# Prologue reordered: rotation tables transposed early, negations, low parts and second duplication moved to the vector engine

A Trainium2 kernel in raw Bass, reviewed for correctness before it was run.

## The reference

~~~python
import numpy as np
import jax
import jax.numpy as jnp
def _softmax(x, axis=-1):
    return jax.nn.softmax(x, axis=axis)
def _gelu(x):
    return jax.nn.gelu(x, approximate=True)
def _silu(x):
    return jax.nn.silu(x)
def _sigmoid(x):
    return jax.nn.sigmoid(x)
def _layernorm(x, axis=-1, eps=1e-05):
    m = jnp.mean(x, axis=axis, keepdims=True)
    v = jnp.var(x, axis=axis, keepdims=True)
    return (x - m) / jnp.sqrt(v + eps)
def _scatter_add(tgt, idx, src, axis=0):
    return tgt.at[idx].add(src)
def _segment_sum(src, seg, n):
    return jax.ops.segment_sum(src, seg, n)
kernel_name = 'mk_cond_resid_d1_seqx_r2_8d1098'
def setup_inputs(seed: int=0):
    np.random.seed(seed)
    _w = jnp.asarray
    def _rec_inputs():
        import jax
        import jax.numpy as jnp
        _rk = jax.random.key(seed)
        x = -0.0003929 + 0.9999 * jax.random.normal(jax.random.fold_in(_rk, 1), (64, 128, 2048), jnp.float32)
        _lenS = 128 - jax.random.randint(jax.random.fold_in(_rk, 7), (64,), 0, max(1, 128 // 4) + 1, jnp.int32)
        _lenS2 = 128 - jax.random.randint(jax.random.fold_in(_rk, 8), (64,), 0, max(1, 128 // 4) + 1, jnp.int32)
        itok_B_8_3872 = jax.random.randint(jax.random.fold_in(_rk, 11), (64,), 8, 3873, jnp.int32)
        return (x, itok_B_8_3872)
    x, itok_B_8_3872 = _rec_inputs()
    def _L0_cond_setup():
        import math
        import jax, jax.numpy as jnp
        import numpy as np
        H, N, B, L = (128, 64, 16, 2048)
        DT_MIN, DT_MAX = (0.001, 0.1)
        def _get_kernel(log_dt, C, log_A_real, A_imag, length):
            Cc = C[..., 0] + 1j * C[..., 1]
            dt = jnp.exp(log_dt)
            A = -jnp.exp(log_A_real) + 1j * A_imag
            dtA = A * dt[:, None]
            P = dtA[:, :, None] * jnp.arange(length, dtype=jnp.float32)
            Cs = Cc * (jnp.exp(dtA) - 1.0) / A
            K = 2.0 * jnp.einsum('hn,hnl->hl', Cs, jnp.exp(P)).real
            return K
        key = jax.random.key(seed)
        ks = jax.random.split(key, 6)
        u = jax.random.normal(ks[0], (B, H, L), dtype=jnp.float32)
        length = jax.random.randint(ks[1], (B,), 0, L)
        log_dt = jax.random.uniform(ks[2], (H,), dtype=jnp.float32) * (math.log(DT_MAX) - math.log(DT_MIN)) + math.log(DT_MIN)
        C = jax.random.normal(ks[3], (H, N, 2), dtype=jnp.float32)
        log_A_real = jnp.log(0.5 * jnp.ones((H, N), dtype=jnp.float32))
        A_imag = math.pi * jnp.broadcast_to(jnp.arange(N, dtype=jnp.float32), (H, N))
        D = jax.random.normal(ks[4], (H,), dtype=jnp.float32)
        return {'u': u, 'length': length, 'log_dt': log_dt, 'C': C, 'log_A_real': log_A_real, 'A_imag': A_imag, 'D': D}
    _L0_cond_all = _L0_cond_setup()
    _L0_cond_in = {k: v for k, v in _L0_cond_all.items() if k in ('log_dt', 'C', 'log_A_real', 'A_imag', 'D')}
    del _L0_cond_all
    return {'x': x, 'itok_B_8_3872': itok_B_8_3872, 'L0_cond_log_dt': _L0_cond_in['log_dt'], 'L0_cond_C': _L0_cond_in['C'], 'L0_cond_log_A_real': _L0_cond_in['log_A_real'], 'L0_cond_A_imag': _L0_cond_in['A_imag'], 'L0_cond_D': _L0_cond_in['D']}
def reference(x, itok_B_8_3872, L0_cond_log_dt, L0_cond_C, L0_cond_log_A_real, L0_cond_A_imag, L0_cond_D):
    import jax
    import jax.numpy as jnp
    def _L0_cond_ref(u, length, log_dt, C, log_A_real, A_imag, D):
        import math
        import jax, jax.numpy as jnp
        import numpy as np
        H, N, B, L = (128, 64, 16, 2048)
        DT_MIN, DT_MAX = (0.001, 0.1)
        def _get_kernel(log_dt, C, log_A_real, A_imag, length):
            Cc = C[..., 0] + 1j * C[..., 1]
            dt = jnp.exp(log_dt)
            A = -jnp.exp(log_A_real) + 1j * A_imag
            dtA = A * dt[:, None]
            P = dtA[:, :, None] * jnp.arange(length, dtype=jnp.float32)
            Cs = Cc * (jnp.exp(dtA) - 1.0) / A
            K = 2.0 * jnp.einsum('hn,hnl->hl', Cs, jnp.exp(P)).real
            return K
        Bq, Hq, Lq = u.shape
        mask = (jnp.arange(Lq) < length[:, None]).astype(u.dtype)
        u_m = u * mask[:, None, :]
        kernel = _get_kernel(log_dt, C, log_A_real, A_imag, Lq)
        n = 2 * Lq
        k_f = jnp.fft.rfft(kernel, n=n)
        u_f = jnp.fft.rfft(u_m, n=n)
        y = jnp.fft.irfft(u_f * k_f, n=n)[..., :Lq]
        y = y + u_m * D[:, None]
        return y * mask[:, None, :]
    x = x + _L0_cond_ref(x, itok_B_8_3872, L0_cond_log_dt, L0_cond_C, L0_cond_log_A_real, L0_cond_A_imag, L0_cond_D)
    return x
_drawn_inputs = setup_inputs
def setup_inputs(seed=0):
    import zlib
    import numpy as np
    out = dict(_drawn_inputs(seed))
    spreads = {'L0_cond_log_A_real': (-0.6931471824645996, 0.2)}
    factors = {}
    for name, (base, spread) in spreads.items():
        noise = np.random.default_rng([zlib.crc32(name.encode()), seed]).standard_normal(out[name].shape)
        drawn = base * np.exp(spread * noise) if base else spread * noise
        out[name] = jnp.asarray(drawn.astype(out[name].dtype))
    for name, factor in factors.items():
        out[name] = (out[name] * factor).astype(out[name].dtype)
    return out
~~~

## The kernel before

This version passed the check below.

~~~python
import math
from contextlib import ExitStack
import concourse.bass as bass
from concourse import mybir
ALU = mybir.AluOpType
ACT = mybir.ActivationFunctionType
F32 = mybir.dt.float32
F32R = mybir.dt.float32r
I32 = mybir.dt.int32
B, H, L, N = 64, 128, 2048, 64
P = 128
BLK = 128
CHUNK = 2 * BLK
HALF = L // 2
CPH = HALF // CHUNK
NC = 2 * CPH
SQ = 16
SLOTS = 6
GROUPS = H // SLOTS
KROW = 384
PAD = BLK - 1
POWERS = [2 ** k for k in range(11)]
NPOW = len(POWERS)
ZCOLS = [(1, 7), (2, 6), (3, 5), (5, 8)]
HOPS = [(1, 7, 1), (1, 6, 2), (0, 4, 4)]
BANKS = 6
STEPS = [("Y1", 8), ("Y1", 12), ("bsel", 8), ("bsel", 12), ("Y1", 0), ("Y1", 4), ("B1", 8), ("B1", 12), ("B2", 8),
         ("B2", 12), ("Y2", 0), ("Y2", 4), ("Y2", 8), ("Y2", 12), ("X1", 8), ("X2", 8), ("X1", 12), ("X2", 12),
         ("bsel", 0), ("bsel", 4), ("B1", 0), ("B1", 4), ("B2", 0), ("B2", 4), ("X1", 0), ("X2", 0), ("X1", 4), ("X2", 4),
         ("K", 0), ("K", 4), ("K", 8), ("K", 12), ("R", 0), ("R", 4), ("R", 8)]
T_K = STEPS.index(("K", 0))
T_R = STEPS.index(("R", 0))
T_END = len(STEPS)
WARM = 32
BY_VECTOR = [20, 21, 22, 25, 27, 33]
def s4d_kernel(nc, x, length, log_dt, C, log_A_real, A_imag, D, out):
    ctx = ExitStack()
    with ctx:
        def sb(name, shape, dt=F32):
            return ctx.enter_context(nc.sbuf_tensor(name, shape, dt))
        def sem(name):
            return ctx.enter_context(nc.semaphore(name))
        krows = nc.dram_tensor("krows", [H, KROW], F32)
        prm = sb("prm", [P, 1 + N])
        cin = sb("cin", [P, 2 * N])
        aim = sb("aim", [P, N])
        dall = sb("dall", [P, H])
        dsel = sb("dsel", [P, 1])
        ilen = sb("ilen", [P, 1], I32)
        flen = sb("flen", [P, 1])
        ex0 = sb("ex0", [P, 1 + N])
        wide = sb("wide", [P, 3 * NPOW * N])
        em1 = sb("em1", [P, N])
        cs = sb("cs", [P, 7, N])
        lre_ = sb("lre", [P, NPOW * N])
        NY = sb("NY", [P, SQ, 3, N])
        NR = sb("NR", [P, 3, 2, 3, N])
        ksb = sb("ksb", [P, SQ, P])
        ident = sb("ident", [P, P])
        dmask = sb("dmask", [P, N])
        W1 = sb("W1", [P, 2, H, SQ])
        W2 = sb("W2", [P, 2, H, SQ])
        B1 = sb("B1", [P, 1, H, SQ])
        B2 = sb("B2", [P, 1, H, SQ])
        q1 = sb("q1", [P, NPOW * N])
        q2 = sb("q2", [P, NPOW * N])
        q3 = sb("q3", [P, NPOW * N])
        q4 = sb("q4", [P, NPOW * N])
        RV = sb("RV", [P, H, 12])
        bsel = sb("bsel", [P, H, SQ])
        zpad = sb("zpad", [P, PAD + 2])
        mask = sb("mask", [P, HALF], I32)
        xall = sb("xall", [P, SLOTS, HALF])
        xs = [xall[:, i, :] for i in range(SLOTS)]
        room = sb("room", [P, 8, NC * B])
        uhi = [[sb(f"uhi{i}{p}", [P, NC * B], F32R) for p in range(2)] for i in range(2)]
        ulo = [[sb(f"ulo{i}{p}", [P, NC * B], F32R) for p in range(2)] for i in range(2)]
        uod = [sb("uod0", [P, NC * B]), room[:, 4]]
        zhi = [sb(f"zhi{i}", [P, NC * B], F32R) for i in range(2)]
        zlo = [sb(f"zlo{i}", [P, NC * B], F32R) for i in range(2)]
        ehi = [sb(f"ehi{i}", [P, 2 * P], F32R) for i in range(2)]
        elo = [sb(f"elo{i}", [P, 2 * P], F32R) for i in range(2)]
        rot = [sb(f"rot{i}", [P, 12, N], F32R) for i in range(2)]
        tw1, tw2 = (room[:, i].rearrange("p (a b c) -> p a b c", a=2, b=SQ) for i in (5, 6))
        pf = [sb("pf0", [P, 2, CHUNK]), room[:, 7].rearrange("p (a q) -> p a q", a=2)]
        fhi = [sb(f"fhi{i}", [P, CHUNK], F32R) for i in range(2)]
        flo = [sb(f"flo{i}", [P, CHUNK], F32R) for i in range(2)]
        traw = [sb(f"traw{i}", [P, CHUNK]) for i in range(2)]
        thi = [sb(f"thi{i}", [P, CHUNK], F32R) for i in range(2)]
        tlo = [sb(f"tlo{i}", [P, CHUNK], F32R) for i in range(2)]
        npn = NPOW * N
        def view(t, a=0):
            return t[:, a:a + npn].rearrange("p (k n) -> p k n", n=N)
        ta, tb, tc_, arg = q1[:, 0:npn], q2[:, 0:npn], q3[:, 0:npn], view(q4)
        mag, lre = view(W1[:].rearrange("p a h i -> p (a h i)")), view(lre_[:])
        NB = room[:].rearrange("p s t -> p (s t)").rearrange("p (i c n) -> p i c n", i=SQ, n=N)
        NX = xall[:, 3:SLOTS, :].rearrange("p s t -> p (s t)").rearrange("p (i c n) -> p i c n", i=SQ, n=N)
        flatb = bsel[:].rearrange("p h i -> p (h i)")
        sn, sh = view(flatb), view(flatb, npn)
        ang, lim = view(wide), view(wide, npn)
        ti = wide[:, 2 * npn:3 * npn].bitcast(I32)
        def bank(name):
            return ctx.enter_context(nc.psum_tensor(name, [P, 512], F32))
        xt = [bank("xt_even"), bank("xt_odd")]
        vb = [bank(f"v{i}") for i in range(2)]
        yb = [[bank(f"y{i}{k}") for k in range(2)] for i in range(2)]
        pro = [vb[0], vb[1], yb[0][0], yb[0][1], yb[1][0], yb[1][1]]
        l1r, norm, g_re, g_im, t1, t2, t3 = (cs[:, i, :] for i in range(7))
        ar, ai = ex0[:, 1:1 + N], aim[:]
        mexp = q4[:, 0:6 * N]
        s_prm = sem("s_prm")
        s_len = sem("s_len")
        s_pool0 = sem("s_pool0")
        s_dve = sem("s_dve")
        s_gp = sem("s_gp")
        s_ang = sem("s_ang")
        s_sin = sem("s_sin")
        s_lam = sem("s_lam")
        s_ex0 = sem("s_ex0")
        s_norm = sem("s_norm")
        s_g = sem("s_g")
        s_nb = sem("s_nb")
        s_ny = sem("s_ny")
        s_nx = sem("s_nx")
        s_yneg = sem("s_yneg")
        s_xneg = sem("s_xneg")
        s_bdup = sem("s_bdup")
        s_rlo = sem("s_rlo")
        s_fill = [sem(f"s_fill{b}") for b in range(BANKS)]
        s_free = [sem(f"s_free{b}") for b in range(BANKS)]
        s_rhi = sem("s_rhi")
        s_kfin = sem("s_kfin")
        s_xini = sem("s_xini")
        s_gpa = sem("s_gpa")
        s_kz = sem("s_kz")
        s_kd = sem("s_kd")
        s_x = [sem(f"s_x{i}") for i in range(SLOTS)]
        s_out = [sem(f"s_out{i}") for i in range(SLOTS)]
        s_t = [sem(f"s_t{i}") for i in range(2)]
        s_tr = sem("s_tr")
        s_et = sem("s_et")
        s_in = sem("s_in")
        s_l = sem("s_l")
        s_intra = sem("s_intra")
        s_y = sem("s_y")
        s_uhi = [sem(f"s_uhi{p}") for p in range(2)]
        s_ulo = [sem(f"s_ulo{p}") for p in range(2)]
        s_uod = sem("s_uod")
        s_zhi = sem("s_zhi")
        s_zlo = sem("s_zlo")
        s_ehi = sem("s_ehi")
        s_elo = sem("s_elo")
        s_fhi = sem("s_fhi")
        s_flo = sem("s_flo")
        s_thi = sem("s_thi")
        s_tlo = sem("s_tlo")
        s_pred = sem("s_pred")
        s_pf = sem("s_pf")
        s_r = sem("s_r")
        x_v = x.rearrange("b h (m f t) -> h f b m t", f=2, t=CHUNK)
        o_v = out.rearrange("b h (m f t) -> h f b m t", f=2, t=CHUNK)
        def groups(eng, body):
            for j in range(SLOTS):
                body(0, j)
            with eng.Fori(1, GROUPS - 1) as g:
                for j in range(SLOTS):
                    body(g, j)
            for h in range((GROUPS - 1) * SLOTS, H):
                body(h // SLOTS, h % SLOTS)
        def e_bank(j):
            return yb[(j + 1) % 2][1][:, 0:2 * P]
        def on(g, j, d):
            return g + (j + d) // SLOTS, (j + d) % SLOTS
        def chan(g, j):
            return g * SLOTS + j
        def exists(g, j, d):
            return not isinstance(g, int) or 0 <= chan(g, j) + d < H
        def double(eng, link, table, re, im, first, ua, ub, done):
            for k in range(4):
                m = 2 ** k
                old, new = slice(SQ - m, SQ), slice(SQ - 2 * m, SQ - m)
                c, s = (t[:, first + k, :].unsqueeze(1).broadcast_to([P, m, N]) for t in (lre, lim))
                a, b = (t[:, 0:N * m].rearrange("p (m n) -> p m n", m=m) for t in (ua, ub))
                eng.tensor_tensor(a, table[:, old, re], c, ALU.mult)
                link(eng.tensor_tensor(b, table[:, old, im], s, ALU.mult))
                link(eng.tensor_tensor(table[:, new, re], a, b, ALU.subtract))
                eng.tensor_tensor(a, table[:, old, im], c, ALU.mult)
                link(eng.tensor_tensor(b, table[:, old, re], s, ALU.mult))
                ins = eng.tensor_tensor(table[:, new, im], a, b, ALU.add)
                if k < 2:
                    link(ins)
                else:
                    ins.then_inc(done, 1)
                    eng.wait_ge(done, k - 1)
        def filled(eng, t):
            eng.wait_ge(s_fill[t % BANKS], t // BANKS + 1)
        def four(t):
            return pro[t % BANKS][:].rearrange("p (i h) -> p i h", h=H)
        def place(t):
            table, i = STEPS[t]
            if table == "K":
                return ksb[:, i:i + 4, :]
            whole = {"Y1": W1[:, 1], "Y2": W2[:, 1], "X1": W1[:, 0], "X2": W2[:, 0], "B1": B1[:, 0], "B2": B2[:, 0],
                     "bsel": bsel[:], "R": RV[:]}[table]
            return whole[:, :, i:i + 4].rearrange("p h i -> p i h")
        block = ctx.enter_context(nc.Block())
        @block.sync
        def _(sp):
            sp.dma_start(prm[:, 0:1], log_dt.rearrange("(h a) -> h a", a=1)).then_inc(s_prm, 16)
            sp.dma_start(prm[:, 1:1 + N], log_A_real).then_inc(s_prm, 16)
            sp.dma_start(cin[:], C.rearrange("h n c -> h (n c)")).then_inc(s_prm, 16)
            sp.dma_start(aim[:], A_imag).then_inc(s_prm, 16)
            sp.dma_start(dall[:], D.rearrange("(a h) -> a h", a=1).broadcast_to([P, H])).then_inc(s_len, 16)
            for f in range(2):
                sp.dma_start(ilen[f * B:(f + 1) * B, :], length.rearrange("(b a) -> b a", a=1)).then_inc(s_len, 16)
            def load_x(g, j):
                for f in range(2):
                    sp.dma_start(xs[j][f * B:(f + 1) * B, :].rearrange("p (m t) -> p m t", t=CHUNK),
                                 x_v[chan(g, j), f]).then_inc(s_x[j], 16)
            def store(g, j):
                for f in range(2):
                    sp.dma_start(o_v[chan(g, j), f],
                                 xs[j][f * B:(f + 1) * B, :].rearrange("p (m t) -> p m t", t=CHUNK)).then_inc(s_out[j], 16)
            def load_t(g, j):
                src = bass.AP(krows.ap().tensor, chan(g, j) * KROW, [[1, P], [1, CHUNK]])
                sp.dma_start(traw[j % 2][:], src).then_inc(s_t[j % 2], 16)
            for j in range(3):
                load_x(0, j)
            sp.wait_ge(s_pool0, 1)
            sp.dma_start(krows.ap()[:, CHUNK:CHUNK + PAD], zpad[:, 0:PAD]).then_inc(s_kz, 16)
            sp.wait_ge(s_kfin, 1)
            for c in range(8):
                dst = bass.AP(krows.ap().tensor, c * KROW, [[SQ, SQ], [8 * KROW, SQ], [1, SQ]])
                sp.dma_start(dst, ksb[c * SQ:(c + 1) * SQ, :, c * SQ:(c + 1) * SQ]).then_inc(s_kd, 16)
            sp.wait_ge(s_kz, 16)
            sp.wait_ge(s_kd, 16 * 8)
            for j in range(2):
                load_t(0, j)
            def slot(g, j):
                h = chan(g, j)
                if exists(g, j, 3):
                    if exists(g, j, -3):
                        sp.wait_ge(s_out[(j + 3) % SLOTS], 32 * on(g, j, 3)[0])
                    load_x(*on(g, j, 3))
                if exists(g, j, 2):
                    sp.wait_ge(s_intra, h + 1)
                    load_t(*on(g, j, 2))
                if exists(g, j, -1):
                    sp.wait_ge(s_pred, 2 * h)
                    store(*on(g, j, -1))
            filled(sp, T_K - 1)
            groups(sp, slot)
            sp.wait_ge(s_pred, 2 * H)
            store((H - 1) // SLOTS, (H - 1) % SLOTS)
            for j in range(SLOTS):
                sp.wait_ge(s_out[j], 32 * len(range(j, H, SLOTS)))
        @block.gpsimd
        def _(pool):
            done = [0]
            def link(ins):
                done[0] += 1
                ins.then_inc(s_gp, 1)
                pool.wait_ge(s_gp, done[0])
            link(pool.memset(zpad[:], 0.0))
            link(pool.memset(ident[:], 0.0))
            link(pool.affine_select(out=ident[:], in_=ident[:], compare_op=ALU.not_equal, fill=1.0, base=0,
                                    pattern=[[-1, P]], channel_multiplier=1))
            link(pool.tensor_tensor(dmask[:], ident[:, 0:N], ident[:, N:2 * N], ALU.add))
            link(pool.iota(mask[0:B, :], pattern=[[2 * CHUNK, CPH], [1, CHUNK]], base=0, channel_multiplier=0))
            link(pool.iota(mask[B:P, :], pattern=[[2 * CHUNK, CPH], [1, CHUNK]], base=CHUNK, channel_multiplier=0))
            pool.engine_nop().then_inc(s_pool0, 1)
            pool.wait_ge(s_ex0, 1)
            pool.wait_ge(s_prm, 16 * 4)
            c_re = cin[:].rearrange("p (n c) -> p c n", c=2)[:, 0, :]
            c_im = cin[:].rearrange("p (n c) -> p c n", c=2)[:, 1, :]
            pool.tensor_tensor(t1, ar, ar, ALU.mult)
            link(pool.tensor_tensor(t2, ai, ai, ALU.mult))
            pool.tensor_tensor(norm, t1, t2, ALU.add).then_inc(s_norm, 1)
            link(pool.tensor_tensor(t3, c_im, ai, ALU.mult))
            link(pool.tensor_tensor(g_re, c_re, ar, ALU.mult))
            link(pool.tensor_tensor(g_re, t3, g_re, ALU.subtract))
            link(pool.tensor_tensor(t3, c_im, ar, ALU.mult))
            link(pool.tensor_tensor(g_im, c_re, ai, ALU.mult))
            link(pool.tensor_tensor(g_im, g_im, t3, ALU.add))
            pool.wait_ge(s_norm, 2)
            pool.tensor_tensor(g_re, g_re, norm, ALU.mult).then_inc(s_g, 1)
            pool.tensor_tensor(g_im, g_im, norm, ALU.mult).then_inc(s_g, 1)
            pool.memset(NB[:, SQ - 1, 1, :], 1.0)
            link(pool.memset(NB[:, SQ - 1, 2, :], 0.0))
            pool.wait_ge(s_lam, 1)
            double(pool, link, NB, 1, 2, 0, q3, q4, s_nb)
            pool.wait_ge(s_rhi, 3)
            for plane, src in ((0, lim), (1, lre)):
                pool.tensor_tensor(NR[:, :, 1, plane, :], src[:, 8:11, :], NR[:, :, 0, plane, :],
                                   ALU.subtract).then_inc(s_rlo, 1)
            pool.tensor_tensor(NR[:, :, 1, 2, :], NR[:, :, 0, 0, :], lim[:, 8:11, :], ALU.subtract).then_inc(s_rlo, 1)
            for t in range(T_K - BANKS, T_K):
                pool.wait_ge(s_free[t % BANKS], t // BANKS + 1)
            def channel(g, j):
                h, k = chan(g, j), j % 2
                if exists(g, j, -2):
                    pool.wait_ge(s_et, h - 1)
                    pool.wait_ge(s_flo, h - 1)
                w1 = W1[:, :, h].unsqueeze(3).broadcast_to([P, 2, SQ, SQ])
                w2 = W2[:, :, h].unsqueeze(3).broadcast_to([P, 2, SQ, SQ])
                b1 = B1[:, 0, h].unsqueeze(1).unsqueeze(1).broadcast_to([P, 2, SQ, SQ])
                b2 = B2[:, 0, h].unsqueeze(1).unsqueeze(1).broadcast_to([P, 2, SQ, SQ])
                if exists(g, j, -1):
                    pool.wait_ge(s_pf, h)
                pool.tensor_tensor(tw1[:], w1, b1, ALU.mult).then_inc(s_gpa, 1)
                pool.tensor_tensor(tw2[:], w2, b2, ALU.mult).then_inc(s_gpa, 1)
                pool.wait_ge(s_gpa, 2 * h + 2)
                pool.tensor_tensor(pf[k][:], tw1[:].rearrange("p a b c -> p a (b c)"),
                                   tw2[:].rearrange("p a b c -> p a (b c)"), ALU.subtract).then_inc(s_pf, 1)
                if exists(g, j, -2):
                    pool.wait_ge(s_l, 3 * h - 3)
                if not exists(g, j, -1):
                    for t in range(T_R, T_END):
                        pool.wait_ge(s_free[t % BANKS], t // BANKS + 1)
                pool.tensor_tensor(rot[k][:], dmask[:].unsqueeze(1).broadcast_to([P, 12, N]),
                                   RV[:, h].unsqueeze(2).broadcast_to([P, 12, N]), ALU.mult).then_inc(s_r, 1)
            groups(pool, channel)
        @block.scalar
        def _(act):
            def copy(dst, src):
                return act.activation(dst, src, ACT.Copy)
            def x_high(g, j, par):
                act.wait_ge(s_tr, 2 * chan(g, j) + 1 + par)
                copy(uhi[j % 2][par][:], xt[par][:]).then_inc(s_uhi[par], 1)
            x_high(0, 0, 0)
            x_high(0, 0, 1)
            act.wait_ge(s_ang, 1)
            flat = ang.rearrange("p k n -> p (k n)")
            act.activation(sn.rearrange("p k n -> p (k n)"), flat, ACT.Sin)
            act.activation(sh.rearrange("p k n -> p (k n)"), flat, ACT.Sin, scale=0.5).then_inc(s_sin, 1)
            act.wait_ge(s_lam, 1)
            copy(NX[:, SQ - 1, 0, :], lre[:, 0, :])
            copy(NX[:, SQ - 1, 1, :], lim[:, 0, :]).then_inc(s_xini, 1)
            copy(NR[:, :, 0, 0, :].bitcast(F32R), lim[:, 8:11, :]).then_inc(s_rhi, 1)
            copy(NR[:, :, 0, 1, :].bitcast(F32R), lre[:, 8:11, :]).then_inc(s_rhi, 1)
            act.activation(NR[:, :, 0, 2, :].bitcast(F32R), lim[:, 8:11, :], ACT.Copy, scale=-1.0).then_inc(s_rhi, 1)
            def half(n):
                return slice(SQ // 2, SQ) if n == 0 else slice(0, SQ // 2)
            def outer(n):
                act.wait_ge(s_nb, n + 1)
                copy(NB[:, half(n), 0, :], NB[:, half(n), 1, :]).then_inc(s_bdup, 1)
                copy(NB[:, half(n), 3, :], NB[:, half(n), 2, :]).then_inc(s_bdup, 1)
            def y_minus(n):
                act.wait_ge(s_ny, n + 1)
                act.activation(NY[:, half(n), 2, :], NY[:, half(n), 0, :], ACT.Copy, scale=-1.0).then_inc(s_yneg, 1)
            def x_minus(n):
                act.wait_ge(s_xini, 1)
                act.wait_ge(s_nx, n + 1)
                act.activation(NX[:, half(n), 2, :], NX[:, half(n), 0, :], ACT.Copy, scale=-1.0).then_inc(s_xneg, 1)
            def take(first, last):
                for t in range(first, last + 1):
                    if t not in BY_VECTOR:
                        filled(act, t)
                        copy(place(t), four(t)).then_inc(s_free[t % BANKS], 1)
            y_minus(0)
            take(0, 1)
            outer(0)
            take(2, 3)
            y_minus(1)
            take(4, 13)
            x_minus(0)
            take(14, 17)
            outer(1)
            take(18, 19)
            x_minus(1)
            take(20, T_END - 1)
            def x_odd(g, j):
                act.wait_ge(s_ulo[1], chan(g, j) + 1)
                copy(uod[j % 2][:], xt[1][:]).then_inc(s_uod, 1)
            def e_high(g, j):
                act.wait_ge(s_et, chan(g, j) + 1)
                copy(ehi[j % 2][:], e_bank(j)).then_inc(s_ehi, 1)
            def f_high(g, j):
                act.wait_ge(s_pf, chan(g, j) + 1)
                if exists(g, j, -2):
                    act.wait_ge(s_y, 2 * chan(g, j) - 2)
                copy(fhi[j % 2][:], pf[j % 2][:, 1, ::-1]).then_inc(s_fhi, 1)
            def t_high(g, j):
                act.wait_ge(s_t[j % 2], 16 * (chan(g, 0) // 2 + j // 2 + 1))
                copy(thi[j % 2][:], traw[j % 2][:, ::-1]).then_inc(s_thi, 1)
            def z_high(g, j, level):
                h = chan(g, j)
                if level:
                    act.wait_ge(s_l, 3 * h + level)
                else:
                    act.wait_ge(s_in, h + 1)
                a, b = (B * c for c in ZCOLS[level])
                copy(zhi[j % 2][:, a:b], vb[j % 2][:, a:b]).then_inc(s_zhi, 1)
            def slot(g, j):
                one, two = on(g, j, 1), on(g, j, 2)
                has1, has2 = exists(g, j, 1), exists(g, j, 2)
                if has1:
                    f_high(*one)
                    x_odd(*one)
                    z_high(*one, 0)
                    t_high(*one)
                    z_high(*one, 1)
                if has2:
                    e_high(*two)
                if has1:
                    z_high(*one, 2)
                if has2:
                    x_high(*two, 0)
                    x_high(*two, 1)
                if has1:
                    z_high(*one, 3)
            e_high(0, 0)
            slot(-1, SLOTS - 1)
            groups(act, slot)
        @block.vector
        def _(dve):
            done = [0]
            def link(ins):
                done[0] += 1
                ins.then_inc(s_dve, 1)
                dve.wait_ge(s_dve, done[0])
            def less(dst, src, high):
                return dve.tensor_tensor(dst, src, high.bitcast(F32), ALU.subtract)
            def x_low(g, j, par):
                dve.wait_ge(s_uhi[par], chan(g, j) + 1)
                less(ulo[j % 2][par][:], xt[par][:], uhi[j % 2][par][:]).then_inc(s_ulo[par], 1)
            LOG2E = 1.0 / math.log(2.0)
            LN2A = 0.693359375
            LN2B = math.log(2.0) - LN2A
            ROUND = 1.5 * 2.0 ** 23
            def exp(dst, src, n, minus1=None):
                k, r, q, i = ta[:, 0:n], tb[:, 0:n], tc_[:, 0:n], ti[:, 0:n]
                link(dve.tensor_scalar(r, src, -87.0, 87.0, ALU.max, ALU.min))
                link(dve.tensor_scalar(k, r, LOG2E, ROUND, ALU.mult, ALU.add))
                link(dve.tensor_scalar(k, k, ROUND, None, ALU.subtract))
                link(dve.scalar_tensor_tensor(out=r, in0=k, scalar=-LN2A, in1=r, op0=ALU.mult, op1=ALU.add))
                link(dve.scalar_tensor_tensor(out=r, in0=k, scalar=-LN2B, in1=r, op0=ALU.mult, op1=ALU.add))
                dve.tensor_scalar(i, k, 127.0, float(2 ** 23), ALU.add, ALU.mult)
                link(dve.tensor_scalar(q, r, 1.0 / math.factorial(7), None, ALU.mult))
                for d in range(6, 0, -1):
                    link(dve.scalar_tensor_tensor(out=q, in0=q, scalar=1.0 / math.factorial(d), in1=r,
                                                  op0=ALU.add, op1=ALU.mult))
                two_k = i.bitcast(F32)
                link(dve.scalar_tensor_tensor(out=dst, in0=q, scalar=1.0, in1=two_k, op0=ALU.add, op1=ALU.mult))
                if minus1 is not None:
                    m = minus1.shape[1]
                    link(dve.tensor_tensor(q[:, 0:m], q[:, 0:m], two_k[:, 0:m], ALU.mult))
                    link(dve.scalar_tensor_tensor(out=minus1, in0=two_k[:, 0:m], scalar=-1.0, in1=q[:, 0:m],
                                                  op0=ALU.add, op1=ALU.add))
            dve.wait_ge(s_prm, 16 * 4)
            exp(ex0[:], prm[:], 1 + N)
            dve.engine_nop().then_inc(s_ex0, 1)
            dt = ex0[:, 0:1]
            link(dve.tensor_scalar(arg[:, 0, :], ex0[:, 1:1 + N], dt, -1.0, ALU.mult, ALU.mult))
            link(dve.tensor_scalar(ang[:, 0, :], aim[:], dt, None, ALU.mult))
            for k in range(1, 6):
                dve.tensor_scalar(arg[:, k, :], arg[:, 0, :], float(POWERS[2 * k]), None, ALU.mult)
            for k in range(1, NPOW):
                ins = dve.tensor_scalar(ang[:, k, :], ang[:, 0, :], float(POWERS[k]), None, ALU.mult)
            link(ins)
            c1 = 6.28125
            c2 = round((2 * math.pi - c1) * 2 ** 21) / 2 ** 21
            c3 = 2 * math.pi - c1 - c2
            flat = ang.rearrange("p k n -> p (k n)")
            link(dve.tensor_scalar(ta, flat, 1.0 / (2 * math.pi), ROUND, ALU.mult, ALU.add))
            link(dve.tensor_scalar(ta, ta, ROUND, None, ALU.subtract))
            for c in (c1, c2, c3):
                link(dve.scalar_tensor_tensor(out=flat, in0=ta, scalar=-c, in1=flat, op0=ALU.mult, op1=ALU.add))
            link(dve.tensor_scalar(flat, flat, 3.1415925, -3.1415925, ALU.min, ALU.max))
            dve.engine_nop().then_inc(s_ang, 1)
            dve.wait_ge(s_norm, 1)
            link(dve.reciprocal(norm, norm))
            dve.tensor_scalar(norm, norm, 2.0, None, ALU.mult).then_inc(s_norm, 1)
            exp(mexp, arg[:, 0:6, :].rearrange("p k n -> p (k n)"), 6 * N, em1[:])
            dve.tensor_copy(mag[:, 0:NPOW:2, :], mexp.rearrange("p (k n) -> p k n", n=N))
            link(dve.tensor_tensor(mag[:, 1:NPOW:2, :], mexp[:, 0:5 * N].rearrange("p (k n) -> p k n", n=N),
                                   mexp[:, 0:5 * N].rearrange("p (k n) -> p k n", n=N), ALU.mult))
            dve.wait_ge(s_sin, 1)
            m, s, f = (t.rearrange("p k n -> p (k n)") for t in (mag, sh, sn))
            link(dve.scalar_tensor_tensor(out=ta, in0=s, scalar=-2.0, in1=s, op0=ALU.mult, op1=ALU.mult))
            dve.tensor_tensor(lim.rearrange("p k n -> p (k n)"), m, f, ALU.mult)
            link(dve.tensor_tensor(ta, m, ta, ALU.mult))
            dve.tensor_tensor(lre.rearrange("p k n -> p (k n)"), m, ta, ALU.add).then_inc(s_lam, 1)
            dve.wait_ge(s_lam, 1)
            l1i = lim[:, 0, :]
            dve.wait_ge(s_g, 2)
            dve.tensor_tensor(t1, l1i, g_im, ALU.mult)
            dve.tensor_tensor(t3, l1i, g_re, ALU.mult)
            link(dve.tensor_tensor(l1r, em1[:], ta[:, 0:N], ALU.add))
            dve.tensor_tensor(t2, l1r, g_re, ALU.mult)
            link(dve.tensor_tensor(l1r, l1r, g_im, ALU.mult))
            dve.tensor_tensor(NY[:, SQ - 1, 1, :], t2, t1, ALU.add)
            link(dve.tensor_tensor(NY[:, SQ - 1, 0, :], t3, l1r, ALU.subtract))
            double(dve, link, NY, 1, 0, 4, q1, q2, s_ny)
            dve.wait_ge(s_xini, 1)
            double(dve, link, NX, 0, 1, 4, q1, q2, s_nx)
            x_low(0, 0, 0)
            x_low(0, 0, 1)
            for k in range(2):
                dve.memset(zhi[k][:, 0:B].bitcast(F32), 0.0)
                dve.memset(zlo[k][:, 0:B].bitcast(F32), 0.0)
            dve.wait_ge(s_len, 48)
            dve.wait_ge(s_pool0, 1)
            dve.tensor_copy(flen[:], ilen[:])
            link(dve.tensor_reduce(dsel[:], ident[:, SQ - 1:P:SQ], mybir.AxisListType.X, ALU.add))
            link(dve.tensor_scalar(dall[:], dall[:], 1.0, dsel[:, 0:1], ALU.add, ALU.mult))
            def take(t):
                filled(dve, t)
                dve.tensor_copy(place(t), four(t)).then_inc(s_free[t % BANKS], 1)
            k0 = ksb[:].rearrange("p g (c i) -> p g c i", i=SQ)[:, :, :, SQ - 1]
            for t in BY_VECTOR:
                if t == T_R + 1:
                    for k in range(T_K, T_R):
                        dve.wait_ge(s_free[k % BANKS], k // BANKS + 1)
                    dve.tensor_tensor(k0, k0, dall[:].rearrange("p (g c) -> p g c", c=8),
                                      ALU.add).then_inc(s_kfin, 1)
                take(t)
            link(dve.tensor_scalar(mask[:], mask[:], flen[:, 0:1], None, ALU.is_lt))
            def e_low(g, j):
                dve.wait_ge(s_ehi, chan(g, j) + 1)
                less(elo[j % 2][:], e_bank(j), ehi[j % 2][:]).then_inc(s_elo, 1)
            def f_low(g, j):
                dve.wait_ge(s_fhi, chan(g, j) + 1)
                less(flo[j % 2][:], pf[j % 2][:, 1, ::-1], fhi[j % 2][:]).then_inc(s_flo, 1)
            def t_low(g, j):
                dve.wait_ge(s_thi, chan(g, j) + 1)
                less(tlo[j % 2][:], traw[j % 2][:, ::-1], thi[j % 2][:]).then_inc(s_tlo, 1)
            def z_low(g, j, level):
                a, b = (B * c for c in ZCOLS[level])
                dve.wait_ge(s_zhi, 4 * chan(g, j) + level + 1)
                less(zlo[j % 2][:, a:b], vb[j % 2][:, a:b], zhi[j % 2][:, a:b]).then_inc(s_zlo, 1)
            def choose(g, j, part):
                a = part * 512
                dve.copy_predicated(xs[j][:, a:a + 512], mask[:, a:a + 512], yb[j % 2][part][:]).then_inc(s_pred, 1)
            def slot(g, j):
                h = chan(g, j)
                one, two, back = on(g, j, 1), on(g, j, 2), on(g, j, -1)
                has1, has2, hasb = exists(g, j, 1), exists(g, j, 2), exists(g, j, -1)
                if hasb:
                    dve.wait_ge(s_y, 2 * h)
                if has1:
                    f_low(*one)
                if hasb:
                    choose(*back, 0)
                if has1:
                    z_low(*one, 0)
                if hasb:
                    choose(*back, 1)
                if has1:
                    t_low(*one)
                    z_low(*one, 1)
                if has2:
                    e_low(*two)
                if has1:
                    z_low(*one, 2)
                if has2:
                    x_low(*two, 0)
                    x_low(*two, 1)
                if has1:
                    z_low(*one, 3)
            e_low(0, 0)
            slot(-1, SLOTS - 1)
            groups(dve, slot)
            for part in range(2):
                dve.wait_ge(s_y, 2 * H - 1 + part)
                choose((H - 1) // SLOTS, (H - 1) % SLOTS, part)
        @block.tensor
        def _(pe):
            pe.wait_ge(s_pool0, 1)
            def turn_x(g, j, par):
                pe.wait_ge(s_x[j], 32 * (g + 1))
                for c in range(CPH):
                    b = 2 * c + par
                    mm = pe.transpose(xt[par][:, c * P:(c + 1) * P], xs[j][:, b * BLK:(b + 1) * BLK], ident[:])
                mm.then_inc(s_tr, 1)
            def turn_e(g, j):
                pe.wait_ge(s_pf, chan(g, j) + 1)
                if exists(g, j, -3):
                    pe.wait_ge(s_pred, 2 * chan(g, j) - 4)
                pe.transpose(e_bank(j)[:, 0:P], pf[j % 2][:, 0, 0:P], ident[:])
                pe.transpose(e_bank(j)[:, P:2 * P], pf[j % 2][:, 0, P:2 * P], ident[:]).then_inc(s_et, 1)
            def three(o, a_hi, a_lo, b_hi, b_lo, start, stop):
                pe.matmul(o, a_hi, b_hi, start=start, stop=False, skip_group_check=True)
                pe.matmul(o, a_hi, b_lo, start=False, stop=False, skip_group_check=True)
                return pe.matmul(o, a_lo, b_hi, start=False, stop=stop, skip_group_check=True)
            def chunk_sums(g, j):
                h, k = chan(g, j), j % 2
                cols = slice(0, (NC - 1) * B)
                pe.wait_ge(s_elo, h + 1)
                if exists(g, j, -2):
                    pe.wait_ge(s_zlo, 4 * h - 4)
                for par in range(2):
                    pe.wait_ge(s_ulo[par], h + 1)
                    e = slice(par * P, (par + 1) * P)
                    mm = three(vb[k][:, B:NC * B], ehi[k][:, e], elo[k][:, e], uhi[k][par][:, cols],
                               ulo[k][par][:, cols], par == 0, False)
                mm.then_inc(s_in, 1)
            def hop(g, j, level):
                h, k = chan(g, j), j % 2
                if level == 0:
                    pe.wait_ge(s_r, h + 1)
                pe.wait_ge(s_zlo, 4 * h + level + 1)
                a, b, by = HOPS[level]
                w = [rot[k][:, 4 * level + 2 * i:4 * level + 2 * i + 2, :].rearrange("p c n -> p (c n)")
                     for i in range(2)]
                cols = slice(B * a, B * b)
                three(vb[k][:, B * (a + by):B * (b + by)], w[0], w[1], zhi[k][:, cols], zlo[k][:, cols], False,
                      level == 2).then_inc(s_l, 1)
            def y_cols(g, j, c):
                return yb[j % 2][c // 2][:, (c % 2) * CHUNK:(c % 2 + 1) * CHUNK]
            def toep_even(g, j, c):
                k, b = j % 2, slice(c * P, (c + 1) * P)
                if c == 0:
                    pe.wait_ge(s_tlo, chan(g, j) + 1)
                    if exists(g, j, -2):
                        pe.wait_ge(s_pred, 2 * chan(g, j) - 2)
                three(y_cols(g, j, c), uhi[k][0][:, b], ulo[k][0][:, b], thi[k][:], tlo[k][:], c % 2 == 0, False)
            def toep_odd(g, j, c):
                k, b = j % 2, slice(c * P, (c + 1) * P)
                if c == 0:
                    pe.wait_ge(s_uod, chan(g, j) + 1)
                mm = pe.matmul(y_cols(g, j, c)[:, BLK:2 * BLK], uod[k][:, b], traw[k][:, :BLK - 1:-1], start=False,
                               stop=False, skip_group_check=True)
                if c == CPH - 1:
                    mm.then_inc(s_intra, 1)
            def from_state(g, j, c):
                k, b = j % 2, slice(c * P, (c + 1) * P)
                if c == 0:
                    pe.wait_ge(s_flo, chan(g, j) + 1)
                    pe.wait_ge(s_zlo, 4 * chan(g, j) + 4)
                mm = three(y_cols(g, j, c), zhi[k][:, b], zlo[k][:, b], fhi[k][:], flo[k][:], False, c % 2 == 1)
                if c % 2:
                    mm.then_inc(s_y, 1)
            def slot(g, j):
                here, one, two = (g, j), on(g, j, 1), on(g, j, 2)
                has0, has1, has2 = exists(g, j, 0), exists(g, j, 1), exists(g, j, 2)
                if has1:
                    chunk_sums(*one)
                if has0 and exists(g, j, -1):
                    toep_even(*here, 0)
                    toep_odd(*here, 0)
                    toep_even(*here, 1)
                    toep_odd(*here, 1)
                if has0:
                    toep_even(*here, 2)
                if has1:
                    hop(*one, 0)
                if has0:
                    toep_odd(*here, 2)
                    toep_even(*here, 3)
                    toep_odd(*here, 3)
                if has2:
                    turn_e(*two)
                    turn_x(*two, 0)
                if not has0:
                    toep_even(*one, 0)
                    toep_odd(*one, 0)
                if has1:
                    hop(*one, 1)
                if has2:
                    turn_x(*two, 1)
                if not has0:
                    toep_even(*one, 1)
                    toep_odd(*one, 1)
                if has0:
                    from_state(*here, 0)
                    from_state(*here, 1)
                if has1:
                    hop(*one, 2)
                if has0:
                    from_state(*here, 2)
                    from_state(*here, 3)
            natural = {"Y1": (NY, 1), "Y2": (NY, 0), "X1": (NX, 0), "X2": (NX, 1), "B1": (NB, 0), "B2": (NB, 2),
                       "bsel": (NB, 1)}
            def turn(first, last):
                for t in range(first, last + 1):
                    name, i = STEPS[t]
                    if t >= BANKS:
                        pe.wait_ge(s_free[t % BANKS], t // BANKS)
                    for r in range(4):
                        if name == "R":
                            src = NR[:, i // 4, r // 2, 1 - r % 2:3 - r % 2, :]
                        else:
                            table, plane = natural[name]
                            src = table[:, i + r, plane:plane + 2, :]
                        mm = pe.transpose(pro[t % BANKS][:, r * P:(r + 1) * P], src.rearrange("p c n -> p (c n)"),
                                          ident[:])
                    mm.then_inc(s_fill[t % BANKS], 1)
            turn_x(0, 0, 0)
            turn_x(0, 0, 1)
            pe.wait_ge(s_lam, 1)
            for _ in range(WARM):
                pe.transpose(pro[BANKS - 1][:, 0:P], ident[:], ident[:])
            pe.wait_ge(s_yneg, 1)
            turn(0, 1)
            pe.wait_ge(s_nb, 1)
            turn(2, 3)
            pe.wait_ge(s_yneg, 2)
            turn(4, 5)
            pe.wait_ge(s_bdup, 2)
            turn(6, 13)
            pe.wait_ge(s_xneg, 1)
            turn(14, 17)
            pe.wait_ge(s_nb, 2)
            turn(18, 19)
            pe.wait_ge(s_bdup, 4)
            turn(20, 23)
            pe.wait_ge(s_xneg, 2)
            turn(24, 27)
            for t in (18, 19):
                pe.wait_ge(s_free[t % BANKS], t // BANKS + 1)
            for g in range(H // 8):
                t = T_K + g // 4
                if g % 4 == 0:
                    pe.wait_ge(s_free[t % BANKS], t // BANKS)
                mm = pe.matmul(pro[t % BANKS][:, (g % 4) * P:(g % 4 + 1) * P],
                               W1[:, 1, 8 * g:8 * g + 8, :].rearrange("p c i -> p (c i)"),
                               bsel[:, 8 * g:8 * g + 8, :].rearrange("p c i -> p (c i)"), start=True, stop=True)
                if g % 4 == 3:
                    mm.then_inc(s_fill[t % BANKS], 1)
            pe.wait_ge(s_rlo, 3)
            turn(T_R, T_END - 1)
            for t in range(T_END - BANKS, T_END):
                pe.wait_ge(s_free[t % BANKS], t // BANKS + 1)
            turn_e(0, 0)
            slot(-1, SLOTS - 1)
            groups(pe, slot)
_INS = ['x', 'itok_B_8_3872', 'L0_cond_log_dt', 'L0_cond_C', 'L0_cond_log_A_real', 'L0_cond_A_imag', 'L0_cond_D']
def kernel(**inputs):
    import numpy as _np
    import concourse.bacc as _bacc
    from concourse import mybir as _mybir
    from concourse.bass_utils import run_bass_kernel_spmd as _run
    nc = _bacc.Bacc("TRN2", target_bir_lowering=False, num_devices=1)
    arrays, args = {}, []
    for name in _INS:
        a = _np.ascontiguousarray(inputs[name])
        arrays[f"in_{name}_dram"] = a
        args.append(nc.dram_tensor(f"in_{name}_dram", a.shape, _mybir.dt.from_np(a.dtype), kind="ExternalInput").ap())
    out = nc.dram_tensor("out_0_dram", inputs["x"].shape, _mybir.dt.float32, kind="ExternalOutput").ap()
    s4d_kernel(nc, *args, out)
    r = _run(nc, [arrays], core_ids=[0])
    return r.results[0]["out_0_dram"]
~~~

## The change

The change shortens the prologue by taking work off the scalar and GpSimd engines. The vector engine now negates planes inside `double`, computes the low halves of `NR`, and duplicates the second half of `NB`. The three "R" steps move from the end of `STEPS` to just after the last "Y1" steps, so only the "K" steps remain at the tail. The first `x_low` calls and the `zhi`/`zlo` memsets move behind the vector engine's share of the PSUM evacuations, and `BY_VECTOR` is rebalanced.

~~~diff
--- before.py
+++ after.py
@@ -23,17 +23,18 @@
 NPOW = len(POWERS)
 ZCOLS = [(1, 7), (2, 6), (3, 5), (5, 8)]
 HOPS = [(1, 7, 1), (1, 6, 2), (0, 4, 4)]
 BANKS = 6
-STEPS = [("Y1", 8), ("Y1", 12), ("bsel", 8), ("bsel", 12), ("Y1", 0), ("Y1", 4), ("B1", 8), ("B1", 12), ("B2", 8),
-         ("B2", 12), ("Y2", 0), ("Y2", 4), ("Y2", 8), ("Y2", 12), ("X1", 8), ("X2", 8), ("X1", 12), ("X2", 12),
-         ("bsel", 0), ("bsel", 4), ("B1", 0), ("B1", 4), ("B2", 0), ("B2", 4), ("X1", 0), ("X2", 0), ("X1", 4), ("X2", 4),
-         ("K", 0), ("K", 4), ("K", 8), ("K", 12), ("R", 0), ("R", 4), ("R", 8)]
+STEPS = [("Y1", 8), ("Y1", 12), ("bsel", 8), ("bsel", 12), ("Y1", 0), ("Y1", 4), ("R", 0), ("R", 4), ("R", 8),
+         ("B1", 8), ("B1", 12), ("B2", 8), ("B2", 12), ("Y2", 0), ("Y2", 4), ("Y2", 8), ("Y2", 12),
+         ("X1", 8), ("X2", 8), ("X1", 12), ("X2", 12), ("bsel", 0), ("bsel", 4),
+         ("B1", 0), ("B1", 4), ("B2", 0), ("B2", 4), ("X1", 0), ("X2", 0), ("X1", 4), ("X2", 4),
+         ("K", 0), ("K", 4), ("K", 8), ("K", 12)]
+T_BSEL = STEPS.index(("bsel", 4))
 T_K = STEPS.index(("K", 0))
-T_R = STEPS.index(("R", 0))
 T_END = len(STEPS)
 WARM = 32
-BY_VECTOR = [20, 21, 22, 25, 27, 33]
+BY_VECTOR = [23, 24, 26, 28, 30, 32]
 def s4d_kernel(nc, x, length, log_dt, C, log_A_real, A_imag, D, out):
     ctx = ExitStack()
     with ctx:
         def sb(name, shape, dt=F32):
@@ -174,9 +175,11 @@
         def chan(g, j):
             return g * SLOTS + j
         def exists(g, j, d):
             return not isinstance(g, int) or 0 <= chan(g, j) + d < H
-        def double(eng, link, table, re, im, first, ua, ub, done):
+        def half(n):
+            return slice(SQ // 2, SQ) if n == 0 else slice(0, SQ // 2)
+        def double(eng, link, table, re, im, first, ua, ub, done, minus=None):
             for k in range(4):
                 m = 2 ** k
                 old, new = slice(SQ - m, SQ), slice(SQ - 2 * m, SQ - m)
                 c, s = (t[:, first + k, :].unsqueeze(1).broadcast_to([P, m, N]) for t in (lre, lim))
@@ -191,8 +194,11 @@
                     link(ins)
                 else:
                     ins.then_inc(done, 1)
                     eng.wait_ge(done, k - 1)
+                    if minus is not None:
+                        eng.tensor_scalar(table[:, half(k - 2), 2, :], table[:, half(k - 2), 0, :], -1.0, None,
+                                          ALU.mult).then_inc(minus, 1)
         def filled(eng, t):
             eng.wait_ge(s_fill[t % BANKS], t // BANKS + 1)
         def four(t):
             return pro[t % BANKS][:].rearrange("p (i h) -> p i h", h=H)
@@ -288,13 +294,8 @@
             pool.memset(NB[:, SQ - 1, 1, :], 1.0)
             link(pool.memset(NB[:, SQ - 1, 2, :], 0.0))
             pool.wait_ge(s_lam, 1)
             double(pool, link, NB, 1, 2, 0, q3, q4, s_nb)
-            pool.wait_ge(s_rhi, 3)
-            for plane, src in ((0, lim), (1, lre)):
-                pool.tensor_tensor(NR[:, :, 1, plane, :], src[:, 8:11, :], NR[:, :, 0, plane, :],
-                                   ALU.subtract).then_inc(s_rlo, 1)
-            pool.tensor_tensor(NR[:, :, 1, 2, :], NR[:, :, 0, 0, :], lim[:, 8:11, :], ALU.subtract).then_inc(s_rlo, 1)
             for t in range(T_K - BANKS, T_K):
                 pool.wait_ge(s_free[t % BANKS], t // BANKS + 1)
             def channel(g, j):
                 h, k = chan(g, j), j % 2
@@ -313,11 +314,8 @@
                 pool.tensor_tensor(pf[k][:], tw1[:].rearrange("p a b c -> p a (b c)"),
                                    tw2[:].rearrange("p a b c -> p a (b c)"), ALU.subtract).then_inc(s_pf, 1)
                 if exists(g, j, -2):
                     pool.wait_ge(s_l, 3 * h - 3)
-                if not exists(g, j, -1):
-                    for t in range(T_R, T_END):
-                        pool.wait_ge(s_free[t % BANKS], t // BANKS + 1)
                 pool.tensor_tensor(rot[k][:], dmask[:].unsqueeze(1).broadcast_to([P, 12, N]),
                                    RV[:, h].unsqueeze(2).broadcast_to([P, 12, N]), ALU.mult).then_inc(s_r, 1)
             groups(pool, channel)
         @block.scalar
@@ -338,38 +336,20 @@
             copy(NX[:, SQ - 1, 1, :], lim[:, 0, :]).then_inc(s_xini, 1)
             copy(NR[:, :, 0, 0, :].bitcast(F32R), lim[:, 8:11, :]).then_inc(s_rhi, 1)
             copy(NR[:, :, 0, 1, :].bitcast(F32R), lre[:, 8:11, :]).then_inc(s_rhi, 1)
             act.activation(NR[:, :, 0, 2, :].bitcast(F32R), lim[:, 8:11, :], ACT.Copy, scale=-1.0).then_inc(s_rhi, 1)
-            def half(n):
-                return slice(SQ // 2, SQ) if n == 0 else slice(0, SQ // 2)
             def outer(n):
                 act.wait_ge(s_nb, n + 1)
                 copy(NB[:, half(n), 0, :], NB[:, half(n), 1, :]).then_inc(s_bdup, 1)
                 copy(NB[:, half(n), 3, :], NB[:, half(n), 2, :]).then_inc(s_bdup, 1)
-            def y_minus(n):
-                act.wait_ge(s_ny, n + 1)
-                act.activation(NY[:, half(n), 2, :], NY[:, half(n), 0, :], ACT.Copy, scale=-1.0).then_inc(s_yneg, 1)
-            def x_minus(n):
-                act.wait_ge(s_xini, 1)
-                act.wait_ge(s_nx, n + 1)
-                act.activation(NX[:, half(n), 2, :], NX[:, half(n), 0, :], ACT.Copy, scale=-1.0).then_inc(s_xneg, 1)
             def take(first, last):
                 for t in range(first, last + 1):
                     if t not in BY_VECTOR:
                         filled(act, t)
                         copy(place(t), four(t)).then_inc(s_free[t % BANKS], 1)
-            y_minus(0)
             take(0, 1)
             outer(0)
-            take(2, 3)
-            y_minus(1)
-            take(4, 13)
-            x_minus(0)
-            take(14, 17)
-            outer(1)
-            take(18, 19)
-            x_minus(1)
-            take(20, T_END - 1)
+            take(2, T_END - 1)
             def x_odd(g, j):
                 act.wait_ge(s_ulo[1], chan(g, j) + 1)
                 copy(uod[j % 2][:], xt[1][:]).then_inc(s_uod, 1)
             def e_high(g, j):
@@ -490,16 +470,19 @@
             dve.tensor_tensor(t2, l1r, g_re, ALU.mult)
             link(dve.tensor_tensor(l1r, l1r, g_im, ALU.mult))
             dve.tensor_tensor(NY[:, SQ - 1, 1, :], t2, t1, ALU.add)
             link(dve.tensor_tensor(NY[:, SQ - 1, 0, :], t3, l1r, ALU.subtract))
-            double(dve, link, NY, 1, 0, 4, q1, q2, s_ny)
+            double(dve, link, NY, 1, 0, 4, q1, q2, s_ny, s_yneg)
+            dve.wait_ge(s_rhi, 3)
+            for plane, src in ((0, lim), (1, lre)):
+                dve.tensor_tensor(NR[:, :, 1, plane, :], src[:, 8:11, :], NR[:, :, 0, plane, :],
+                                  ALU.subtract).then_inc(s_rlo, 1)
+            dve.tensor_tensor(NR[:, :, 1, 2, :], NR[:, :, 0, 0, :], lim[:, 8:11, :], ALU.subtract).then_inc(s_rlo, 1)
             dve.wait_ge(s_xini, 1)
-            double(dve, link, NX, 0, 1, 4, q1, q2, s_nx)
-            x_low(0, 0, 0)
-            x_low(0, 0, 1)
-            for k in range(2):
-                dve.memset(zhi[k][:, 0:B].bitcast(F32), 0.0)
-                dve.memset(zlo[k][:, 0:B].bitcast(F32), 0.0)
+            double(dve, link, NX, 0, 1, 4, q1, q2, s_nx, s_xneg)
+            dve.wait_ge(s_nb, 2)
+            dve.tensor_copy(NB[:, half(1), 0, :], NB[:, half(1), 1, :]).then_inc(s_bdup, 1)
+            dve.tensor_copy(NB[:, half(1), 3, :], NB[:, half(1), 2, :]).then_inc(s_bdup, 1)
             dve.wait_ge(s_len, 48)
             dve.wait_ge(s_pool0, 1)
             dve.tensor_copy(flen[:], ilen[:])
             link(dve.tensor_reduce(dsel[:], ident[:, SQ - 1:P:SQ], mybir.AxisListType.X, ALU.add))
@@ -508,14 +491,17 @@
                 filled(dve, t)
                 dve.tensor_copy(place(t), four(t)).then_inc(s_free[t % BANKS], 1)
             k0 = ksb[:].rearrange("p g (c i) -> p g c i", i=SQ)[:, :, :, SQ - 1]
             for t in BY_VECTOR:
-                if t == T_R + 1:
-                    for k in range(T_K, T_R):
-                        dve.wait_ge(s_free[k % BANKS], k // BANKS + 1)
-                    dve.tensor_tensor(k0, k0, dall[:].rearrange("p (g c) -> p g c", c=8),
-                                      ALU.add).then_inc(s_kfin, 1)
                 take(t)
+            x_low(0, 0, 0)
+            x_low(0, 0, 1)
+            for t in range(T_K, T_END):
+                dve.wait_ge(s_free[t % BANKS], t // BANKS + 1)
+            dve.tensor_tensor(k0, k0, dall[:].rearrange("p (g c) -> p g c", c=8), ALU.add).then_inc(s_kfin, 1)
+            for k in range(2):
+                dve.memset(zhi[k][:, 0:B].bitcast(F32), 0.0)
+                dve.memset(zlo[k][:, 0:B].bitcast(F32), 0.0)
             link(dve.tensor_scalar(mask[:], mask[:], flen[:, 0:1], None, ALU.is_lt))
             def e_low(g, j):
                 dve.wait_ge(s_ehi, chan(g, j) + 1)
                 less(elo[j % 2][:], e_bank(j), ehi[j % 2][:]).then_inc(s_elo, 1)
@@ -696,19 +682,21 @@
             pe.wait_ge(s_nb, 1)
             turn(2, 3)
             pe.wait_ge(s_yneg, 2)
             turn(4, 5)
+            pe.wait_ge(s_rlo, 3)
+            turn(6, 8)
             pe.wait_ge(s_bdup, 2)
-            turn(6, 13)
+            turn(9, 16)
             pe.wait_ge(s_xneg, 1)
-            turn(14, 17)
+            turn(17, 20)
             pe.wait_ge(s_nb, 2)
-            turn(18, 19)
+            turn(21, 22)
             pe.wait_ge(s_bdup, 4)
-            turn(20, 23)
+            turn(23, 26)
             pe.wait_ge(s_xneg, 2)
-            turn(24, 27)
-            for t in (18, 19):
+            turn(27, 30)
+            for t in (T_BSEL - 1, T_BSEL):
                 pe.wait_ge(s_free[t % BANKS], t // BANKS + 1)
             for g in range(H // 8):
                 t = T_K + g // 4
                 if g % 4 == 0:
@@ -717,10 +705,8 @@
                                W1[:, 1, 8 * g:8 * g + 8, :].rearrange("p c i -> p (c i)"),
                                bsel[:, 8 * g:8 * g + 8, :].rearrange("p c i -> p (c i)"), start=True, stop=True)
                 if g % 4 == 3:
                     mm.then_inc(s_fill[t % BANKS], 1)
-            pe.wait_ge(s_rlo, 3)
-            turn(T_R, T_END - 1)
             for t in range(T_END - BANKS, T_END):
                 pe.wait_ge(s_free[t % BANKS], t // BANKS + 1)
             turn_e(0, 0)
             slot(-1, SLOTS - 1)
~~~

## The check

The check is the build for the chip, then a run in the instruction-level simulator with its race detector on. The run must end, and the outputs must be finite and agree with the reference within bounds. The ways it can end:

A. it passes
B. a data race: two accesses to the same memory (SBUF, PSUM or DRAM) that nothing orders, a PSUM bank conflict among them
C. a semaphore race: a wait that different increments can meet, or an increment or clear that is not ordered with a wait and can change what the wait sees
D. deadlock or hang: instructions wait on each other for ever, whether the build finds the cycle, the simulator stops, or the run times out
E. NaN or inf turns up in an output or on the way
F. wrong values: finite, but they differ from the reference by more than the check allows
G. a read of memory that was never written or still holds another tile's data, or an access out of bounds
H. the build refuses the kernel: no space, an operand or instruction that the hardware rules do not allow, or a check of the builder such as low-precision accumulation
I. the chip stops the program with an error

## The review, before the run

**Step numbering.** The new list has 35 entries: R is 6–8, "bsel" 0 and 4 are 21 and 22, and K is 31–34, so `T_BSEL`=22 and `T_K`=31. The literal `turn` ranges (6–8, 9–16, 17–20, 21–22, 23–26, 27–30) match the tables whose semaphores are awaited before them. No use of `T_R` remains.

**PSUM banks.** Step t waits for `s_free[t % 6] >= t // 6`, so each bank's previous step is evacuated before it is refilled. ACT and DVE both increment `s_free`, but within a bank each increment follows a PE fill that waited for the previous one. From step 23 on, ACT takes 25, 27, 29, 31, 33, 34 and DVE takes 23, 24, 26, 28, 30, 32, both ascending, so no cycle forms. The final wait covers 29–34, one step per bank.

**Negations.** `NY` plane 2 is written after `eng.wait_ge(done, k - 1)`, so plane 0 is complete. The same holds for `NX`. PE waits for `s_yneg` and `s_xneg` at 1 and 2, all from one engine. Safe.

**NR.** DVE waits for `s_rhi >= 3`, then makes three increments of `s_rlo`. PE waits for 3 before `turn(6, 8)`. Every plane is written. The subtraction and its operands are unchanged.

**Removed Pool wait for RV.** Pool waits for the frees of 25–30, which imply that steps 6–8 are free on banks 0–2. `rot` is safe.

**Aliases.**
- `room[4..7]` covers `NB` rows 8–15. Pool reaches them only after step 30 is free, and ACT only after fill 34.
- The DVE duplication touches rows 0–7 only.
- `NX` sits in x slots 3–5. `filled(sp, T_K - 1)` waits for step 30, the last X transpose.

**K.** `k0` is updated after frees 31–34. The matmuls read `bsel` after frees 21 and 22. `x_low` still precedes the next `turn_x`, because `chunk_sums` waits for `s_ulo`.

**s_bdup, the least trusted place.** Previously ACT made all four increments, and `outer(1)` came after fills that PE issued beyond its wait for 2. Now ACT's `outer(0)` makes two, and DVE makes two after `dve.wait_ge(s_nb, 2)`. PE still waits for an intermediate value: `pe.wait_ge(s_bdup, 2)` before `turn(9, 16)`.

Nothing orders the two sources. DVE's path to its increments waits for `s_rhi`, `s_xini` and `s_nb`; the two ACT signals are given before `outer(0)`. DVE waits for neither `outer(0)` nor PE's wait. By counts alone, two ACT, one of each, or two DVE increments can meet the wait for 2. The count no longer says that planes 0 and 3 of rows 8–15 are ready, which steps 9–12 read.

The data itself is protected by another route. Step 8 in `turn(6, 8)` needs `s_free[2] >= 1`. ACT gives that by evacuating step 2, after `outer(0)` in its program order. Both ACT increments have therefore landed when PE reaches the wait, and the transposes read correct bytes. In time, ACT should also come first, since DVE still has the whole `NX` doubling to run.

The semaphore discipline is still broken: increments from two unordered engines, with a wait below their total. A detector that demands a determined set of increments per wait will report it. One that credits PE's prior knowledge of ACT's increments may let it through. The wait for 4 is sound, since it needs all four. The other shared semaphores, `s_free` and `s_norm`, order their increments across engines. `s_bdup` is the only exception among them. A separate semaphore for the DVE copies would remove the doubt.

**Numerics and build.** Multiplying by -1 and copying are exact on either engine. No shape, dtype or allocation changes.

Chances: A 0.33, B 0.03, C 0.58, D 0.02, E 0.005, F 0.02, G 0.005, H 0.01, I 0.00.

Forecast: C.

## The result

The version passed the check.

## Which parts matter

Each of these was run through the same check:

- the change without its part at lines 195 to 296 (from `def filled(eng, t):`) of the kernel before: failed with a data race ("RaceCondition: Single-core race (core 0) / WRITE(NR) without proper synchronization with prior op WRITE(NR) which is DVE instruction #95, but this WRITE is only synchronized with DVE instructions through #63. / Prior Instruction I-1627 : DVE TensorTensor wait:S[s_rhi]>=3 out=[dt.float32@NR_set+192:[[1152, 128], [384, 3], [1, 64]]] in=[dt.float32@wide_set+1216:[[2112, 128], [1, 192]], dt.float32@NR_set:[[1152, 128], [384, 3], [1, 64]]] op=AluOpType.subtract  update:S[s_rlo]++1")
- the change without its part at lines 348 to 371 (from `def y_minus(n):`) of the kernel before: failed with a data race ("RaceCondition: Single-core race (core 0) / WRITE(NY) without proper synchronization with prior op WRITE(NY) which is DVE instruction #89, but this WRITE is only synchronized with DVE instructions through #88. / Prior Instruction I-1625 : DVE TensorScalarPtr wait:S[s_ny]>=1 out=[dt.float32@NY_set+1664:[[3072, 128], [192, 8], [1, 64]]] in=[dt.float32@NY_set+1536:[[3072, 128], [192, 8], [1, 64]], -1] op0=AluOpType.mult reverse0=False op1=AluOpType.bypass reverse1=False apply_transpose=False is_tensor_scalar_addr=False is_scalar_tensor_tensor=False is_tensor")

## Why

**What the pass says about `s_bdup`.** It now has two sources: ACT in `outer(0)` and DVE after `dve.wait_ge(s_nb, 2)`. Neither source orders the other. The question is whether DVE's increments can stand in for ACT's at `pe.wait_ge(s_bdup, 2)`, and in this code order they cannot.
- ACT runs `take(0, 1)`, `outer(0)`, then `take(2, T_END - 1)`.
- PE runs `turn(6, 8)` before that wait. For t=8, `pe.wait_ge(s_free[t % BANKS], t // BANKS)` is `s_free[2] >= 1`.
- The first increment of `s_free[2]` is ACT's evacuation of step 2, which follows both copies of `outer(0)`.

So both ACT increments are in the count when PE arrives. The wait is already satisfied, and early DVE increments would only raise the count to 3 or 4. The later `pe.wait_ge(s_bdup, 4)` needs all four.

Steps 6 and 7 would not give this, because their waits name steps 0 and 1, which ACT evacuates before `outer(0)`. If the wait for 2 stood before `turn(6, 8)`, PE would lack that knowledge: steps 0–5 wait on no `s_free` (not run). The pass does not show whether the detector credits this chain or has a weaker rule for mixed increments.

**One writer per plane.** The two runs with a part left out decide this.
- Without the part at 195 to 296, Pool keeps its three subtractions into `NR` while DVE makes them too. That part also holds the new negation in `double`, so the run lacks it: the subtraction is DVE #95, right after the six doubling operations that follow #88, with no negation counted between. The reported race does not involve the negation. The tool reports WRITE(NR) against a DVE TensorTensor at `NR_set+192`. That is 1·3·64, plane 0 of the low half.
- Without the part at 348 to 371, ACT keeps `y_minus`. The tool reports WRITE(NY) against the DVE negation at `NY_set+1664`, which is 8·192+128, row 8, plane 2. The other write was synchronized through #88 and the negation is #89. That fits: the restored `y_minus` waits on `s_ny`, which is raised before the negation.

In both cases the move fails when the old owner's writes are left in as they were coded.

**Negations.** `half(k - 2)` gives rows 8–15 at k=2 and rows 0–7 at k=3, each after `eng.wait_ge(done, k - 1)`. For `NX`, row 15 comes from ACT, and `dve.wait_ge(s_xini, 1)` precedes `double`. PE's wait on `s_xneg` therefore covers that row as well.

**`RV` without Pool's own wait.** The R steps are 6–8, on banks 0–2. Pool waits for the frees of steps 25–30, which cover all six banks. A bank's later fill needs its earlier free, so steps 6–8 are evacuated before `rot` reads `RV`. Had the R steps stayed last, the removed wait would have been needed (not run).

**Aliases.** `room[:, 4]` to `room[:, 7]` hold `NB` rows 8–15. The last step reading `NB` is 26, and Pool waits through step 30. DVE's copies touch rows 0–7, whose space is not reused. `filled(sp, T_K - 1)` is the fill of step 30, the last X step, before `NX` is overwritten by loads.

**Tail.** K steps are 31–34. DVE waits for all four frees before adding to `k0`, so it does not depend on which engine evacuated them. The late `x_low` is safe because `chunk_sums` waits on `s_ulo` before the next `turn_x`. The late memsets of `zhi` and `zlo` precede every `z_low`, and `from_state` waits on `s_zlo`.

**Not settled.** No run isolates the `s_bdup` split or the reordered steps, and no timing is shown.

## On a chip

The simulator pass leaves the speed and the chip's own numerics open; no chip run is shown. The `s_bdup` argument needs ACT's increments to land in program order, which rests on the code's order and on the Trainium skill's PSUM page: the ScalarE queue is strict FIFO, and an update attached to an engine instruction fires on completion.

## The review in hindsight

The review forecast C and the version passed. It located the sensitive place and also wrote the fact that closes it: "Both ACT increments have therefore landed when PE reaches the wait, and the transposes read correct bytes." It then set this aside with "A detector that demands a determined set of increments per wait will report it", a rule that no tool text shown states, though outcome C's wording, "a wait that different increments can meet", comes near it. The review did allow that a detector crediting PE's prior knowledge might let the version through. "The semaphore discipline is still broken" does not follow from its own finding. What matters here is whether DVE's increments can replace ACT's at that wait, and `s_free[2] >= 1` at step 8 rules that out. "By counts alone, two ACT, one of each, or two DVE increments can meet the wait for 2" is true of counts alone, as it says; the order the next paragraph established is what rules out the last two. The checks of banks, `RV`, aliases and negations were sound, and the result agrees with them.

## What to carry to other kernels

When work moves from one engine to another, check that the old owner's instructions are gone: both runs that kept the old owner failed with a write against write race. When a shared counter gains a second source, list which increments the waiter already knows of through its other waits. If those alone meet the count, the new source cannot satisfy the wait in their place, and this kernel passed with such a wait. Check too that those are the increments that guard the data read after the wait, since such a wait says nothing of what the new source writes. Recheck that chain whenever steps or waits are reordered, since it can hang on a single step.
